# A change to a kernel

A Trainium2 kernel in raw Bass. Each change is traced through the code before it is run; then its result is given, and at the end why.

## The inputs

From the reference program:

~~~python
kernel_name = 'mk_cond_seq_d2_seqx_r2_d5aec8'
~~~

The reference program's inputs, by name, type and shape:

~~~text
x: float32 [2, 2048, 512]
cond_1024: float32 [2, 512]
mask_BxSxSx11_ik0: int32 [2, 2048, 2048, 11]
L0_cond_W_self: float32 [512, 1024]
L0_cond_b_self: float32 [512]
L0_cond_w_bias: float32 [11]
L0_cond_b_bias: float32 []
L0_cond_Wq: float32 [2, 512, 512]
L0_cond_bq: float32 [2, 512]
L0_cond_Wk: float32 [2, 512, 512]
L0_cond_bk: float32 [2, 512]
L0_cond_Wout: float32 [2, 16, 32, 512]
L0_cond_bout: float32 [2, 512]
L1_cond_Wqkv: float32 [512, 1536]
L1_cond_bqkv: float32 [1536]
L1_cond_Wproj: float32 [512, 512]
L1_cond_bproj: float32 [512]
L1_cond_W1: float32 [512, 2048]
L1_cond_b1: float32 [2048]
L1_cond_W2: float32 [2048, 512]
L1_cond_b2: float32 [512]
L1_cond_Wt: float32 [512, 3072]
L1_cond_bt: float32 [3072]
L1_cond_g1: float32 [512]
L1_cond_be1: float32 [512]
L1_cond_g2: float32 [512]
L1_cond_be2: float32 [512]
~~~

## The kernel

This version passes the check below. Parts that the changes do not touch are left out, as marked.

~~~python
import concourse.bass as bass
from concourse import mybir
from contextlib import ExitStack
import numpy as np
F32 = mybir.dt.float32
F32R = mybir.dt.float32r
I32 = mybir.dt.int32
ALU = mybir.AluOpType
ACT = mybir.ActivationFunctionType
AX = mybir.AxisListType
P = 128
B = 2
S = 2048
# ... lines 14 to 26 left out
EPS = 1e-5
# ... lines 28 to 50 left out
def steps(eng, sem, first=0):
    count = [0]
    def link(ins):
        count[0] += 1
        ins.then_inc(sem, 1)
        eng.wait_ge(sem, first + count[0])
    return link
def raw(ap):
    return ap.bitcast(F32)
class Mem:
    def __init__(self, nc, ctx, tag):
        self.nc, self.ctx, self.tag, self.used = nc, ctx, tag, []
    def sb(self, name, shape, dt=F32, side=None):
        return self.ctx.enter_context(self.nc.sbuf_tensor(f"{self.tag}_{name}", shape, dt, side=side))
    def ps(self, name, shape=(P, 512), dt=F32):
        return self.ctx.enter_context(self.nc.psum_tensor(f"{self.tag}_{name}", list(shape), dt))
    def sem(self, name):
        self.used.append(self.nc.alloc_semaphore(f"{self.tag}_{name}"))
        return self.used[-1]
# ... lines 70 to 72 left out
    def retire(self):
        self.nc.clear_and_free_semaphores(self.used)
        self.nc.all_engine_barrier()
    def sems(self, name, n):
        return [self.sem(f"{name}{i}") for i in range(n)]
def setup_phase(nc, io, keep):
    with ExitStack() as ctx:
# ... lines 80 to 114 left out
        ld_t = m.sems("ld_t", 3)
# ... lines 116 to 124 left out
        dv = m.sem("dv")
# ... lines 126 to 209 left out
        def _(pool):
# ... lines 211 to 220 left out
            for b in range(B):
                pool.wait_ge(w1_ready, B)
                nc.gpsimd.tensor_tensor(LW[:, 1, b, :, 0:D], WsT[:, 0:DC, :], LW[:, 0, b, :, 0:D], ALU.subtract).then_inc(w1_ready, 1)
        @block.vector
        def _(dve):
            link = steps(dve, dv)
            dve.wait_ge(ld_small, 16 * 6)
            dve.wait_ge(e_ready, 1)
            link(nc.vector.tensor_scalar_add(e_cond[:], e_cond[:], 1.0))
            link(nc.vector.reciprocal(e_cond[:], e_cond[:]))
            dve.wait_ge(cleared, 4)
            silu_v = pads[:, SILU:SILU + DC, 0:B]
            nc.vector.tensor_tensor(silu_v, cond_v, e_cond[:].rearrange("p (c b) -> p c b", b=B), ALU.mult).then_inc(silu_ready, 1)
# ... lines 234 to 245 left out
            for j in range(DC):
                cq = pads[:, CQ + j * B:CQ + (j + 1) * B, 0].unsqueeze(2).to_broadcast([P, B, NONGT])
                last = nc.vector.tensor_tensor(qnz[:, j], nz[:].rearrange("p (b m) -> p b m", b=B), cq, ALU.mult)
            link(last)
            for j in range(DC):
                last = nc.vector.scalar_tensor_tensor(sf20[:, j, :, 0:NONGT], turned_a[:, j, B:2 * B, 0:NONGT], col("b_self", j),
                                                      qnz[:, j], ALU.add, ALU.add)
# ... lines 253 to 257 left out
            for d in range(2):
                bk = col("bk", d * DC, DC).unsqueeze(2).unsqueeze(3).to_broadcast([P, DC, B, NONGT])
                last = nc.vector.tensor_tensor(kt[:, d].rearrange("p j (b m) -> p j b m", b=B), turned_k[:, d, :, :, 0:NONGT], bk, ALU.add)
            link(last)
            dve.wait_ge(cleared, 8)
            for r in range(HPC):
                dst = Kblk[r * HD:(r + 1) * HD, :, :, :, r * NONGT:(r + 1) * NONGT].rearrange("p d j b m -> p (d j) b m")
                src = kt[r * HD:(r + 1) * HD].rearrange("p d j (b m) -> p (d j) b m", m=NONGT)
                last = nc.vector.tensor_scalar(dst, src, SCALE, None, ALU.mult)
# ... lines 267 to 277 left out
            nc.vector.tensor_tensor(gates[64:64 + B, 0, :], pb[6][64:64 + B, :], gates[64:64 + B, 0, :], ALU.add).then_inc(gate_ready, 1)
            dve.wait_ge(row_hi, 1)
            nc.vector.tensor_tensor(row_parts[0:64, 1, part(0)], rows_a[0:64, :], row_parts[0:64, 0, part(0)], ALU.subtract)
            dve.wait_ge(row_hi, 2)
            nc.vector.tensor_tensor(row_parts[64:P, 1, part(0)], pb[5][64:P, :], row_parts[64:P, 0, part(0)], ALU.subtract).then_inc(parts_ready, 1)
            for n in (1, 2):
                dve.wait_ge(row_hi, n + 2)
                nc.vector.tensor_tensor(row_parts[:, 1, part(n)], pb[n][:, 0:width(n)], row_parts[:, 0, part(n)], ALU.subtract).then_inc(parts_ready, 1)
            dve.wait_ge(mod_done, 2)
            nc.vector.tensor_copy(mod_rows[1][0:96, :], pb[7][0:96, :]).then_inc(mod_read, 1)
            nc.vector.tensor_tensor(gates[64:64 + B, 1, :], pb[7][64:64 + B, :], gates[64:64 + B, 1, :], ALU.add).then_inc(gate_ready, 1)
            def column(n):
# ... lines 290 to 293 left out
                return nc.vector.tensor_scalar(tp[:, n, :], src, cols[:, bt + ch:bt + ch + 1], None, ALU.add)
            def per_chunk(ap):
                return ap.unsqueeze(2).to_broadcast([P, B, S // 512, DC])
            def modulation(k):
# ... lines 298 to 301 left out
                link(nc.vector.tensor_scalar_add(scale1[:, k], scale, 1.0))
                link(nc.vector.tensor_tensor(moda[:, k], scale1[:, k], g, ALU.mult))
                link(nc.vector.tensor_tensor(modb[:, k], scale1[:, k], be, ALU.mult))
                link(nc.vector.tensor_tensor(modb[:, k], modb[:, k], shift, ALU.add))
# ... lines 306 to 308 left out
            for b in range(B):
                for d in range(2):
                    for ic in range(DC):
                        dve.wait_ge(h_hi, n + 1)
                        at = slice(D + d * HM, D + (d + 1) * HM)
                        nc.vector.tensor_tensor(LW[:, 1, b, ic, at], pb[6 + n % 2][:, 0:HM], LW[:, 0, b, ic, at], ALU.subtract).then_inc(h_lo, 1)
# ... lines 315 to 317 left out
                        if n % 8 == 7:
                            link(last)
# ... lines 320 to 414 left out
def graph_phase(nc, io, keep):
    with ExitStack() as ctx:
        m = Mem(nc, ctx, "gat")
        NT = B * S // P
# ... lines 419 to 427 left out
        mf = [m.sb(f"mf{i}", [P, MW]) for i in range(2)]
        mw = [m.sb(f"mw{i}", [P, MW]) for i in range(2)]
        zeros = m.sb("zeros", [P, 1, 1])
        n4 = [m.sb(f"n4{i}", [P, P], F32R) for i in range(2)]
        count = m.sb("count", [P, 2 * NONGT])
        vb = m.sb("vb", [P, 2 * NONGT])
        neg = m.sb("neg", [P, 2 * NONGT])
        open_ = m.sb("open", [P, 2 * NONGT])
        bias = m.sb("bias", [P, 2 * NONGT])
        aff = m.sb("aff", [P, 2, HM])
        prob = m.sb("prob", [P, 2, HM])
        top = m.sb("top", [P, 2 * H])
        total = m.sb("total", [P, 2 * H])
        wT = m.sb("wT", [GM, 2, DC * P])
        p_aff = m.ps("p_aff", [P, 2, 512])
        p_sf = [m.ps(f"p_sf{i}") for i in range(2)]
        p_wT = m.ps("p_wT", [P, 2, 512])
        p_n = m.ps("p_n")
# ... lines 446 to 452 stand in the diff
        sf_done, w_ready, wT_done, wT_ready, att_done, x1_ready, mask_read, dv, terms = [
            m.sem(x) for x in ("sf_done", "w_ready", "wT_done", "wT_ready", "att_done", "x1_ready", "mask_read", "dv", "terms")]
        NPIECE = DC * 3
# ... lines 456 to 462 stand in the diff
            for t in range(NT):
                body(t, t % 2, t // NB, t % NB)
        def piece(n):
            return n // 3, slice(n % 3 * D, (n % 3 + 1) * D)
        @block.sync
        def _(sp):
            def load(t, s, b, tb):
                sp.dma_start(xT[s][:], xT_v[:, :, b, bass.ds(tb * P, P)]).then_inc(loaded[s], 16)
                sp.dma_start(msk[s][:], io["mask"][bass.ds(t * P, P), :]).then_inc(loaded[s], 16)
            def load_row(t):
                if t >= 5:
                    sp.wait_ge(stored[(t - 5) % 2], (t - 5) // 2 * 16 + 16)
                sp.dma_start(xrow[t % 5][:], io["x"][t * P:(t + 1) * P, :]).then_inc(row_loaded[t % 5], 16)
            def store(t, s):
                sp.wait_ge(x1_ready, t + 1)
                sp.dma_start(io["x1_d"][bass.ds(t * P, P), :], xrow[t % 5][:]).then_inc(stored[s], 16)
            for t in range(2):
                load(t, t, 0, t)
# ... lines 481 to 483 left out
            def body(t, s, b, tb):
# ... lines 485 to 487 left out
                    load(t + 2, s, b, tb + 2)
                elif b + 1 < B:
                    load(t + 2, s, b + 1, tb + 2 - NB)
                if at_least(t, 1):
                    store(t - 1, 1 - s)
                    if t + 3 < NT:
                        load_row(t + 3)
                if W_LOAD <= t < W_LOAD + NPIECE:
                    c, at = piece(t - W_LOAD)
                    sp.dma_start(stage[:, c, at], io["Wqkv"][c * P:(c + 1) * P, at]).then_inc(w_loaded[t - W_LOAD], 16)
                if X_LOAD <= t < X_LOAD + 8:
                    k, nt = divmod(t - X_LOAD, 4)
                    if t == X_LOAD:
                        sp.wait_ge(w_lo, NPIECE)
                        for x in stored:
                            sp.wait_ge(x, 16 * 4)
                    src = io["x1_d"][(k * 4 + nt) * P:(k * 4 + nt + 1) * P, :]
                    sp.dma_start(x_rows[k][:, nt, :], src).then_inc(first_x[k], 16)
# ... lines 506 to 512 stand in the diff
            nc.gpsimd.memset(zeros[:], 0.0).then_inc(ones_ready, 1)
            for k in range(2):
                nc.gpsimd.memset(raw(n4[k][:]), 0.0).then_inc(ones_ready, 1)
            pool.wait_ge(ones_ready, 3)
            def mask_terms(t):
                pool.wait_ge(mask_read, t + 1)
                if t >= 1:
                    pool.wait_ge(sub_ready, t)
                nc.gpsimd.tensor_scalar(open_[:], count[:], 0.0, None, ALU.is_gt).then_inc(terms, 1)
                nc.gpsimd.tensor_scalar(neg[:], count[:], 0.0, NEG, ALU.is_le, ALU.mult).then_inc(terms, 1)
                pool.wait_ge(terms, t * 4 + 2)
                nc.gpsimd.tensor_tensor(neg[:], vb[:], neg[:], ALU.add).then_inc(terms, 1)
                pool.wait_ge(terms, t * 4 + 3)
                nc.gpsimd.tensor_scalar(bias[:], neg[:], keep["bb"][:], None, ALU.add).then_inc(terms, 1)
            def body(t, s, b, tb):
                pool.wait_ge(loaded[s], (t - s) * 16 + 32)
                if at_least(t, 2):
                    pool.wait_ge(sf_done, t - 1)
                if at_least(t, 2):
                    pool.wait_ge(mask_read, t - 1)
                nc.gpsimd.tensor_tensor(xs[s][:, 0], xT[s][:], zeros[:].to_broadcast([P, DC, P]), ALU.add).then_inc(x_part, 1)
                nc.gpsimd.tensor_copy(mf[s][:], msk[s][:]).then_inc(mask_part, 1)
                pool.wait_ge(x_part, t + 1)
                nc.gpsimd.tensor_tensor(xs[s][:, 1], xT[s][:], xs[s][:, 0], ALU.subtract).then_inc(x_split, 1)
                if t >= 1:
                    mask_terms(t - 1)
                pool.wait_ge(mask_part, t + 1)
                nc.gpsimd.tensor_tensor(mw[s][:], mf[s][:], keep["wl_bc"][:], ALU.mult).then_inc(mask_ready, 1)
                if W_LOW <= t < W_LOW + NPIECE:
                    c, at = piece(t - W_LOW)
                    pool.wait_ge(w_hi, t - W_LOW + 1)
                    nc.gpsimd.tensor_tensor(W[:, 1, c, at], stage[:, c, at], W[:, 0, c, at], ALU.subtract).then_inc(w_lo, 1)
            per_batch(pool, body)
            mask_terms(NT - 1)
        @block.scalar
        def _(act):
            def row_sum(t):
                act.wait_ge(row_loaded[t % 5], (t // 5 + 1) * 16)
                if t >= 2:
                    act.wait_ge(n_done, t - 1)
                if t >= 1:
                    act.wait_ge(sums_ready, t)
                nc.scalar.activation(unused[:], xrow[t % 5][:], ACT.Identity, accum_out=sums[t % 2][:]).then_inc(sums_ready, 1)
            row_sum(0)
            row_sum(1)
# ... lines 558 to 563 stand in the diff
                nc.scalar.activation(wT[:], p_wT[0:GM], ACT.Identity).then_inc(wT_ready, 1)
                if t + 2 < NT:
                    row_sum(t + 2)
                if W_HIGH <= t < W_HIGH + NPIECE:
                    c, at = piece(t - W_HIGH)
                    act.wait_ge(w_loaded[t - W_HIGH], 16)
                    nc.scalar.activation(W[:, 0, c, at], stage[:, c, at], ACT.Identity).then_inc(w_hi, 1)
            per_batch(act, body)
        @block.vector
        def _(dve):
            NL = 4
            def mask_sums(t, s):
                dve.wait_ge(mask_ready, t + 1)
                if t >= 1:
                    dve.wait_ge(terms, t * 4)
                nc.vector.tensor_reduce(count[:], mf[s][:].rearrange("p (k l) -> p k l", l=L), AX.X, ALU.add)
                nc.vector.tensor_reduce(vb[:], mw[s][:].rearrange("p (k l) -> p k l", l=L), AX.X, ALU.add).then_inc(mask_read, 1)
            def row_flags(t, s):
                dve.wait_ge(n_done, t + 1)
# ... lines 583 to 587 left out
            def rest(t, s):
# ... lines 589 to 591 left out
                nc.vector.scalar_tensor_tensor(xrow[t % 5][:], p_sf[s][:], 0.0, xrow[t % 5][:], ALU.max, ALU.add).then_inc(x1_ready, 1)
            mask_sums(0, 0)
            row_flags(0, 0)
            def body(t, s, b, tb):
                link = steps(dve, dv, t * NL)
# ... lines 597 to 599 left out
                    return ap.rearrange("p (d h) -> p d h", d=2).unsqueeze(3).to_broadcast([P, 2, H, NONGT])
                a4 = aff[:].rearrange("p d (h m) -> p d h m", m=NONGT)
                dve.wait_ge(aff_done, t + 1)
                dve.wait_ge(terms, t * 4 + 4)
                if at_least(t, 1):
                    dve.wait_ge(exp_ready, t)
                nc.vector.tensor_tensor(a4, p_aff[:, :, 0:HM].rearrange("p d (h m) -> p d h m", m=NONGT),
                                        heads(open_[:]), ALU.mult).then_inc(aff_read, 1)
                dve.wait_ge(aff_read, t + 1)
                link(nc.vector.tensor_tensor(a4, a4, heads(bias[:]), ALU.add))
                link(nc.vector.tensor_reduce(top[:], aff[:].rearrange("p d (h m) -> p (d h) m", m=NONGT), AX.X, ALU.max))
                nc.vector.tensor_tensor(a4, a4, of_head(top[:]), ALU.subtract).then_inc(sub_ready, 1)
                if before(t, NT - 1):
                    mask_sums(t + 1, 1 - s)
                    row_flags(t + 1, 1 - s)
                p4 = prob[:].rearrange("p d (h m) -> p d h m", m=NONGT)
                dve.wait_ge(exp_ready, t + 1)
                link(nc.vector.tensor_reduce(total[:], prob[:].rearrange("p d (h m) -> p (d h) m", m=NONGT), AX.X, ALU.add))
                link(nc.vector.reciprocal(total[:], total[:]))
# ... lines 619 to 625 stand in the diff
            pe.wait_ge(ones_ready, 3)
            def row_sums(t, s):
                pe.wait_ge(sums_ready, t + 1)
                if t >= 1:
                    pe.wait_ge(n_ready, t)
                nc.tensor.matmul(p_n[:, 0:P], sums[s][:].to_broadcast([P, P]), ident[:], start=True, stop=True).then_inc(n_done, 1)
            def scores(t, s, b):
                pe.wait_ge(x_split, t + 1)
                if at_least(t, 1):
                    pe.wait_ge(aff_read, t)
                outs = [(p_aff[:, d, 0:HM], slice(D + d * HM, D + (d + 1) * HM)) for d in range(2)]
                for k, w in PASSES:
                    for c in range(DC):
                        for o, at in outs:
                            nc.tensor.matmul(o, xs[s][:, k, c, :], LW[:, w, b, c, at], start=(k + w + c == 0), stop=False)
                pe.wait_ge(n_ready, t + 1)
                for o, at in outs:
                    last = nc.tensor.matmul(o, n4[s][:], r4[:, b, at], start=False, stop=True)
# ... lines 644 to 655 left out
            def body(t, s, b, tb):
# ... lines 657 to 675 left out
                if before(t, NT - 2):
                    row_sums(t + 2, s)
            per_batch(pe, body)
def norm_rows(nc, dve, link, x, stats, mv, rstd, tmp, var_ready, root_ready, n):
    ve, r = tmp[:, 0:4], rstd[:]
    for nt in range(3):
        last = nc.vector.bn_stats(stats[:, nt, :], x[:, nt, :])
    link(last)
    nc.vector.bn_stats(stats[:, 3, :], x[:, 3, :])
    for nt in range(3):
        last = nc.vector.bn_aggr(mv[:, nt, :], stats[:, nt, :])
    link(last)
    nc.vector.tensor_scalar_add(ve[:, 0:3], mv[:, 0:3, 1], EPS)
    link(nc.vector.bn_aggr(mv[:, 3, :], stats[:, 3, :]))
    nc.vector.tensor_scalar_add(ve[:, 3:4], mv[:, 3:4, 1], EPS).then_inc(var_ready, 1)
    dve.wait_ge(root_ready, n + 1)
    link(nc.vector.reciprocal(r, tmp[:, 4:8]))
    link(nc.vector.tensor_tensor(tmp[:, 8:12], r, r, ALU.mult))
    link(nc.vector.tensor_tensor(tmp[:, 8:12], tmp[:, 8:12], ve, ALU.mult))
    link(nc.vector.tensor_scalar(tmp[:, 8:12], tmp[:, 8:12], -0.5, 1.5, ALU.mult, ALU.add))
    link(nc.vector.tensor_tensor(r, r, tmp[:, 8:12], ALU.mult))
NORM_LINKS = 8
def qkv_phase(nc, io, keep):
    with ExitStack() as ctx:
        m = Mem(nc, ctx, "qkv")
        NCH = B * S // 512
        cols, ident, modA, modB = keep["cols"], keep["ident"], keep["modA"], keep["modB"]
        W, xr, xn = keep["q_W"], keep["q_x"], keep["q_xn"]
        bv = m.sb("bv", [P, D])
        rows = keep["VB"][:].rearrange("p b d j n -> p (b d j) n").rearrange("p (k j) n -> p k (j n)", k=4)
        th, vs = [rows[:, 0], rows[:, 1]], [rows[:, 2], rows[:, 3]]
        flat = keep["LW"][:].rearrange("p k b c n -> p (k b c n)")
# ... lines 708 to 715 stand in the diff
        pM = [m.ps(f"pM{i}") for i in range(2)]
        b_loaded = m.sem("b_loaded")
        x_loaded, q_stored, v_stored = m.sems("x_loaded", 2), m.sems("q_stored", 4), m.sems("v_stored", 2)
        var_ready, root_ready, xn_ready, tr_done, h_hi, h_lo = [
            m.sem(x) for x in ("var_ready", "root_ready", "xn_ready", "tr_done", "h_hi", "h_lo")]
        q_done, q_hi, q_lo, v_done, v_ready, dv, stats_done = [
            m.sem(x) for x in ("q_done", "q_hi", "q_lo", "v_done", "v_ready", "dv", "stats_done")]
        aggr_done = m.sem("aggr_done")
        first_q, first_k, first_mx = keep["a_q"], keep["a_k"], keep["a_mx"]
        heads_loaded, m_done, m_read = m.sem("heads_loaded"), m.sem("m_done"), m.sem("m_read")
        top_ready, nm_hi, top_rows, ones_ready = [m.sem(x) for x in ("top_ready", "nm_hi", "top_rows", "ones_ready")]
        block = m.block()
        ORDER = [("q", 0), ("q", 1), ("v", 0), ("q", 2), ("q", 3), ("h", 0), ("v", 1), ("h", 1), ("q", 4), ("h", 2), ("q", 5),
                 ("h", 3), ("v", 2), ("q", 6), ("q", 7), ("v", 3)]
        NM, AHEAD = 64, 24
        USES = [(0, q) for q in range(NM)] + [(1, 0), (1, 1), "turn"] + [(1, q) for q in range(2, AHEAD)]
        TURN = USES.index("turn")
        HEADS = NCH // B
# ... lines 734 to 737 left out
        k_v = io["qk_d"][1].rearrange("a (g h p) n -> a g p h n", h=2, p=HD)[:, 0]
        def maxima_behind(i, e):
            if (i, e) not in SLOTS:
                return range(0)
            at = SLOTS.index((i, e))
            return range(at * len(USES) // len(SLOTS), (at + 1) * len(USES) // len(SLOTS))
        x_v = io["x1_d"].rearrange("(n p) d -> p n d", p=P)
        @block.sync
        def _(sp):
            def load(i, s):
                sp.dma_start(xr[s], x_v[:, bass.ds(i * 4, 4), :]).then_inc(x_loaded[s], 16)
            sp.dma_start(bv[:], io["rows"][5:6, :].to_broadcast([P, D])).then_inc(b_loaded, 16)
            def load_heads(i):
                at = slice(i * 512, (i + 1) * 512)
                for x in (q_stored[0], q_stored[1], q_stored[2], q_stored[3]):
                    sp.wait_ge(x, 16 * 2 * (i + 1))
                for r in range(3):
                    sp.dma_start(raw(first_q[r * HD:(r + 1) * HD, :, at]), q_v[(0, 0, 1)[r], :, :, at]).then_inc(heads_loaded, 16)
# ... lines 756 to 762 stand in the diff
                        load_heads(i - 1)
                    if kind == "q":
                        sp.wait_ge(q_lo, i * 8 + j + 1)
                        dst = io["qk_d"][j // 4, :, (j % 4) * P:(j % 4 + 1) * P, bass.ds(i * 512, 512)]
                        sp.dma_start(dst.rearrange("a p n -> p a n"), raw(qs[j % 4])).then_inc(q_stored[j % 4], 16)
                    elif kind == "v":
                        sp.wait_ge(v_ready, i * 4 + j + 1)
                        sp.dma_start(io["v_d"][bass.ds(i * 512 + j * P, P), :], vs[j % 2]).then_inc(v_stored[j % 2], 16)
                    if TURN in maxima_behind(i, e):
                        sp.wait_ge(m_read, TURN + 1)
                        for w in range(2):
                            for h in range(2):
                                row = first_q[3 * HD + w:3 * HD + w + 1, h, 0:S // 2]
                                sp.dma_start(raw(row).rearrange("a (t n) -> a t n", n=P), raw(nm[h * 8:(h + 1) * 8, w, :])).then_inc(top_rows, 16)
            for i in range(NCH):
                body(i, i % 2)
            for x in q_stored:
                sp.wait_ge(x, 16 * 2 * NCH)
            for x in v_stored:
                sp.wait_ge(x, 16 * 2 * NCH)
            sp.wait_ge(top_rows, 64)
# ... lines 784 to 794 stand in the diff
                if c >= 2 or at_least(i, 1):
                    act.wait_ge(h_lo, i * 4 + c - 1)
                if c == 0 and at_least(i, 2):
                    act.wait_ge(v_done, i * 4 - 4)
# ... lines 799 to 805 stand in the diff
                for e, (kind, j) in enumerate(ORDER):
                    if e == 2 and before(i, NCH - 1):
                        root(i + 1)
                    if kind == "q":
                        n = i * 8 + j
                        act.wait_ge(q_done, n + 1)
                        if j >= 2 or at_least(i, 1):
                            act.wait_ge(q_lo, n - 1)
                        if j >= 4 or at_least(i, 1):
                            act.wait_ge(q_stored[j % 4], (i * 2 + j // 4) * 16)
                        bias = cols[:, COLS["bqk"][0] + j:COLS["bqk"][0] + j + 1]
                        nc.scalar.activation(tq[j % 2][:], pq[n % 3][:], ACT.Identity, bias=bias)
                        nc.scalar.activation(qs[j % 4][:, 0, :], pq[n % 3][:], ACT.Identity, bias=bias).then_inc(q_hi, 1)
                    elif kind == "h" and before(i, NCH - 1):
                        h_parts(i + 1, 1 - s, j)
            for i in range(NCH):
                body(i, i % 2)
        @block.vector
        def _(dve):
            def row_stats(i, s, rows):
                if at_least(i, 2) and rows[0] == 0:
                    dve.wait_ge(x_loaded[s], (i - s) * 8)
# ... lines 828 to 843 stand in the diff
                link(nc.vector.tensor_scalar(t, t, -0.5, 1.5, ALU.mult, ALU.add))
                link(nc.vector.tensor_tensor(r, r, t, ALU.mult))
            def normal(i, s, rows):
                if at_least(i, 1) and rows[0] == 0:
                    dve.wait_ge(tr_done, i * 4)
                for nt in rows:
                    nc.vector.tensor_scalar(xn[:, nt, :], xr[s][:, nt, :], mv[:, nt, 0:1], rstd[:, nt:nt + 1],
                                            ALU.subtract, ALU.mult).then_inc(xn_ready, 1)
            def norm_behind(e, i, s):
                if e == 0:
                    row_stats(i, s, (0, 1))
                elif e == 1:
                    row_stats(i, s, (2, 3))
                    variances(i)
                elif e == 2:
                    factors(i)
                    normal(i, s, (0, 1))
                elif e == 3:
                    normal(i, s, (2, 3))
            def maximum(at):
                dve.wait_ge(m_done, at + 1)
                if at == TURN:
                    turned = pM[at % 2][0:S // P, 0:P]
                    nc.vector.tensor_copy(nm[:, 0, :], turned).then_inc(nm_hi, 1)
                    dve.wait_ge(nm_hi, 1)
                    nc.vector.tensor_tensor(nm[:, 1, :], turned, nm[:, 0, :], ALU.subtract).then_inc(m_read, 1)
                    return
                half, q = USES[at]
                if (half, q) == (1, 0):
                    dve.wait_ge(top_ready, 1)
                nc.vector.tensor_reduce(first_mx[:, q // 4, q % 4:q % 4 + 1], pM[at % 2][:], AX.X, ALU.max).then_inc(m_read, 1)
                if at == NM - 1:
                    dve.wait_ge(m_read, NM)
                    nc.vector.tensor_reduce(top[:], first_mx[:], AX.X, ALU.max, negate=True).then_inc(top_ready, 1)
# ... lines 878 to 885 stand in the diff
            def body(i, s):
                for e, (kind, j) in enumerate(ORDER):
                    if kind == "q":
                        dve.wait_ge(q_hi, i * 8 + j + 1)
                        nc.vector.tensor_tensor(qs[j % 4][:, 1, :], tq[j % 2][:], qs[j % 4][:, 0, :], ALU.subtract).then_inc(q_lo, 1)
                    elif kind == "h":
                        if before(i, NCH - 1):
                            h_low(i + 1, 1 - s, j)
                    else:
                        dve.wait_ge(v_done, i * 4 + j + 1)
                        if j >= 2 or at_least(i, 1):
                            dve.wait_ge(v_stored[j % 2], (i * 2 + j // 2) * 16)
                        nc.vector.tensor_tensor(vs[j % 2], pv[:], bv[:], ALU.add).then_inc(v_ready, 1)
                    for q in maxima_behind(i, e):
                        maximum(q)
                    if before(i, NCH - 1):
                        norm_behind(e, i + 1, 1 - s)
            for i in range(NCH):
                body(i, i % 2)
# ... lines 905 to 912 stand in the diff
                    last = nc.tensor.transpose(pT[c % 2][:, nt * P:(nt + 1) * P], xn[:, nt, c * P:(c + 1) * P], ident[:])
                last.then_inc(tr_done, 1)
            for c in range(DC):
                transposes(0, c)
            def maximum(at):
                if at == 0:
                    pe.wait_ge(heads_loaded, 6 * HEADS * 16)
                if at >= 2:
                    pe.wait_ge(m_read, at - 1)
                if at == TURN:
                    pe.wait_ge(top_ready, 1)
                    nc.tensor.transpose(pM[at % 2][0:S // P, 0:P], top[:], ident[:]).then_inc(m_done, 1)
                    return
                half, q = USES[at]
                h, t, mc = q // 32, half * 8 + q // 4 % 8, q % 4
                nc.tensor.matmul(pM[at % 2][:], first_q[0:3 * HD, h, t * P:(t + 1) * P], first_k[0:3 * HD, h, mc * 512:(mc + 1) * 512],
                                 start=True, stop=True).then_inc(m_done, 1)
            def body(i, s):
# ... lines 931 to 961 left out
def attention_phase(nc, io, keep):
    with ExitStack() as ctx:
# ... lines 964 to 997 left out
        loaded, v_loaded, o_stored = m.sems("loaded", U), m.sems("v_loaded", 2), m.sem("o_stored")
# ... lines 999 to 1002 left out
        top_rows = m.sems("top_rows", U)
        first_sent, sent = m.sems("first_sent", 2), m.sems("sent", 2)
# ... lines 1005 to 1131 left out
        def _(pool):
# ... lines 1133 to 1140 left out
            def send(n, i, j):
# ... lines 1142 to 1147 left out
                nc.gpsimd.dma_start(gathered[i][:], prob[step % PR][:], accum_op=ALU.add).then_inc(sent[i], 16)
            def split(n):
# ... lines 1150 to 1154 left out
                nc.gpsimd.tensor_tensor(inv[:, 1, :], rec[:], inv[:, 0, :], ALU.subtract).then_inc(inverted, 1)
            for g in range(NG):
                for half in range(2):
                    n = g * 2 + half
                    for i in range(1, NA + 1):
# ... lines 1160 to 1171 left out
                        nc.gpsimd.tensor_tensor(acc[half][:], old[:], new[:], ALU.add).then_inc(added, 1)
# ... lines 1173 to 1237 left out
        def _(dve):
# ... lines 1239 to 1248 left out
            def parts(n):
# ... lines 1250 to 1256 left out
                nc.vector.tensor_tensor(nm[:, 1, :], turned, nm[:, 0, :], ALU.subtract).then_inc(m_read, 1)
            def invert(n):
# ... lines 1259 to 1261 left out
                nc.vector.reciprocal(rec[:], packed[:]).then_inc(rec_ready, 1)
# ... lines 1263 to 1351 left out
def proj_phase(nc, io, keep):
    with ExitStack() as ctx:
        m = Mem(nc, ctx, "prj")
        NCH = B * S // 512
# ... lines 1356 to 1369 left out
        of = [keep["p_of"], m.sb("of1", [P, DC, 512])]
        ht = [m.sb(f"ht{i}", [P, 512]) for i in range(4)]
        stats, mv = m.sb("stats", [P, 4, 6]), m.sb("mv", [P, 4, 2])
        rstd, tmp, shift = m.sb("rstd", [P, 4]), m.sb("tmp", [P, 8]), m.sb("shift", [P, 4])
# ... lines 1374 to 1379 left out
        o_loaded, z_loaded, x_loaded = m.sems("o_loaded", 2), m.sems("z_loaded", 2), m.sems("x_loaded", 2)
        ones_ready, bias_split, b_stored = m.sem("ones_ready"), m.sem("bias_split"), m.sem("b_stored")
        x_stored, h_stored = m.sems("x_stored", 2), m.sems("h_stored", 4)
        var_ready, root_ready, xn_ready, tr_done, h_ready, o_hi, o_lo = [
            m.sem(x) for x in ("var_ready", "root_ready", "xn_ready", "tr_done", "h_ready", "o_hi", "o_lo")]
        p_done, x2_ready, stats_done, dv, o_scaled, rows_ready, bias_ready = [
            m.sem(x) for x in ("p_done", "x2_ready", "stats_done", "dv", "o_scaled", "rows_ready", "bias_ready")]
# ... lines 1387 to 1429 left out
        def _(act):
# ... lines 1431 to 1446 left out
            def root(i):
                act.wait_ge(var_ready, i + 1)
                nc.scalar.activation(tmp[:, 4:8], tmp[:, 0:4], ACT.Sqrt).then_inc(root_ready, 1)
            def normal(i, s):
# ... lines 1451 to 1453 left out
                for nt in range(4):
                    nc.scalar.activation(xn[:, nt, :], x2[s][:, nt, :], ACT.Identity, bias=shift[:, nt:nt + 1],
                                         scale=rstd[:, nt:nt + 1]).then_inc(xn_ready, 1)
# ... lines 1457 to 1464 left out
            root(0)
            normal(0, 0)
            for i in range(NCH):
# ... lines 1468 to 1481 left out
                if i + 1 < NCH:
                    root(i + 1)
# ... lines 1484 to 1487 left out
        def _(pool):
            def low(i, s, c):
                pool.wait_ge(o_hi, i * DC + c + 1)
                nc.gpsimd.tensor_tensor(os_[s][:, 1, c, :], of[s][:, c, :], os_[s][:, 0, c, :], ALU.subtract).then_inc(o_lo, 1)
# ... lines 1492 to 1498 left out
            def body(i, s):
# ... lines 1500 to 1502 left out
                if i == 0:
                    pool.wait_ge(w_lo, DC)
                    nc.gpsimd.tensor_tensor(scaled[:], stage[:], gate[1][:].unsqueeze(1).to_broadcast([P, DC, D]), ALU.mult).then_inc(late_scaled, 1)
                if i == 2:
                    pool.wait_ge(late_hi, 1)
                    nc.gpsimd.tensor_tensor(W[1][:, 1], scaled[:], W[1][:, 0], ALU.subtract).then_inc(late_w, 1)
# ... lines 1509 to 1511 left out
        def _(dve):
            def scale(i, s, c, factor):
# ... lines 1514 to 1516 left out
                nc.vector.tensor_tensor(of[s][:, c, :], of[s][:, c, :], factor[:], ALU.mult).then_inc(o_scaled, 1)
            for c in range(DC):
                scale(0, 0, c, pp[c])
            for c in range(DC):
                nc.vector.tensor_tensor(scaled[:, c, :], stage[:, c, :], gate[0][:], ALU.mult).then_inc(w_scaled, 1)
            for c in range(DC):
                dve.wait_ge(w_hi, c + 1)
                nc.vector.tensor_tensor(W[0][:, 1, c, :], scaled[:, c, :], W[0][:, 0, c, :], ALU.subtract).then_inc(w_lo, 1)
            for b in range(B):
                nc.vector.tensor_tensor(bias_row[:, b, :], bp[0:1, :], gate[b][0:1, :], ALU.mult).then_inc(bias_ready, 1)
# ... lines 1527 to 1529 left out
            for b in range(B):
                dve.wait_ge(bias_ready, B + b + 1)
                nc.vector.tensor_tensor(bias_lo[:, b, :], bias_row[:, b, :], bias_hi[:, b, :], ALU.subtract).then_inc(bias_split, 1)
            def body(i, s):
                link = steps(dve, dv, i * 6)
                for nt in range(4):
# ... lines 1536 to 1542 left out
                    nc.vector.tensor_tensor(row, pp[nt][:], xr[s][:, nt, :], ALU.add).then_inc(x2_ready, 1)
# ... lines 1544 to 1546 left out
                    nc.vector.bn_stats(stats[:, nt, :], row).then_inc(stats_done, 1)
                    dve.wait_ge(stats_done, n + 1)
                    last = nc.vector.bn_aggr(mv[:, nt, :], stats[:, nt, :])
                link(last)
                ve, r, rp, t = tmp[:, 0:4], rstd[:], pr[:, 0:4], pr[:, 4:8]
                nc.vector.tensor_scalar_add(ve, mv[:, :, 1], EPS).then_inc(var_ready, 1)
                dve.wait_ge(root_ready, i + 1)
                if at_least(i, 1):
                    dve.wait_ge(xn_ready, i * 4)
                nc.vector.reciprocal(r, tmp[:, 4:8])
                link(nc.vector.reciprocal(rp, tmp[:, 4:8]))
                link(nc.vector.tensor_tensor(t, rp, r, ALU.mult))
                link(nc.vector.tensor_tensor(t, t, ve, ALU.mult))
                link(nc.vector.tensor_scalar(t, t, -0.5, 1.5, ALU.mult, ALU.add))
                link(nc.vector.tensor_tensor(rp, t, r, ALU.mult))
                nc.vector.tensor_copy(r, rp)
                nc.vector.scalar_tensor_tensor(shift[:], rp, -1.0, mv[:, :, 0], ALU.mult, ALU.mult).then_inc(rows_ready, 1)
# ... lines 1564 to 1566 left out
        def _(pe):
# ... lines 1568 to 1596 left out
            def turn(i, c):
                if c == 0:
                    pe.wait_ge(xn_ready, i * 4 + 4)
# ... lines 1600 to 1630 left out
def mlp_phase(nc, io, keep):
    with ExitStack() as ctx:
        m = Mem(nc, ctx, "mlp")
        NCH = B * S // 512
# ... lines 1635 to 1647 left out
        w_loaded, w_hi, w_lo = m.sems("w_loaded", 2), m.sem("w_hi"), m.sem("w_lo")
        h_loaded, x_loaded, g_loaded, stored = m.sems("h_loaded", 2), m.sems("x_loaded", 2), m.sems("g_loaded", 2), m.sems("stored", 4)
# ... lines 1650 to 1663 left out
        def _(sp):
# ... lines 1665 to 1685 left out
            def body(i, s):
# ... lines 1687 to 1692 left out
                for nt in range(4):
                    sp.wait_ge(y_ready, i * 4 + nt + 1)
                    sp.dma_start(io["out"][bass.ds(i * 512 + nt * P, P), :], y[nt][:]).then_inc(stored[nt], 16)
# ... lines 1696 to 1698 left out
            for x in stored:
# ... lines 1700 to 1737 left out
        def _(pool):
            def body(i, s):
                for c in range(DC):
                    pool.wait_ge(h_hi, i * 4 + c + 1)
                    nc.gpsimd.tensor_tensor(hs[s][:, 1, c, :], hf[c % 2][:], hs[s][:, 0, c, :], ALU.subtract).then_inc(h_lo, 1)
            tiles(pool, NCH, 2, body)
        @block.vector
        def _(dve):
            def split_low(n):
                dve.wait_ge(w_hi, n + 1)
                nc.vector.tensor_tensor(piece(n)(1), xr[n % 2][:], piece(n)(0), ALU.subtract).then_inc(w_lo, 1)
            split_low(0)
            split_low(1)
            def low(n, j):
                dve.wait_ge(u_hi, n + 1)
                nc.vector.tensor_tensor(us[j % 2][:, 1, :], tu[j % 2][:], us[j % 2][:, 0, :], ALU.subtract).then_inc(u_lo, 1)
            def outputs(i, s):
                dve.wait_ge(x_loaded[s], (i - s) * 8 + 16)
                dve.wait_ge(g_loaded[s], (i - s) * 8 + 16)
                for nt in range(4):
                    dve.wait_ge(a_done, i * 4 + nt + 1)
                    if at_least(i, 1):
                        dve.wait_ge(stored[nt], i * 16)
                    nc.vector.tensor_tensor(y[nt][:], pa[nt][:], b2[:], ALU.add).then_inc(a_read, 1)
                for nt in range(4):
                    dve.wait_ge(a_read, i * 4 + nt + 1)
                    nc.vector.tensor_tensor(y[nt][:], y[nt][:], gate[s][:], ALU.mult).then_inc(gated, 1)
                for nt in range(4):
                    dve.wait_ge(gated, i * 4 + nt + 1)
                    nc.vector.tensor_tensor(y[nt][:], y[nt][:], xr[s][:, nt, :], ALU.add).then_inc(y_ready, 1)
# ... lines 1768 to 1813 left out
def build(nc, io, upto=9):
    for name, shape, dt in [("x1_d", (B * S, D), F32), ("gate_d", (2, B * S // 512, D), F32),
                            ("qk_d", (2, 2, D, B * S), F32), ("v_d", (B * S, D), F32),
                            ("o_d", (D, B * S), F32), ("z_d", (2, H, B * S), F32), ("x2_d", (B * S, D), F32), ("h2_d", (D, B * S), F32)]:
        io[name] = nc.dram_tensor(name, shape, dt, kind="Internal").ap()
    with ExitStack() as ctx:
        m = Mem(nc, ctx, "keep")
        keep = {"cols": m.sb("cols", [P, NCOLS]), "ident": m.sb("ident", [P, P]),
                "modA": m.sb("modA", [P, 2, B * S // 512 * DC]), "modB": m.sb("modB", [P, 2, B * S // 512 * DC])}
        with ExitStack() as early:
            e = Mem(nc, early, "graph")
            keep["floor4"] = e.sb("floor4", [4, 1])
            keep["wl_bc"] = e.sb("wl_bc", [P, 2 * NONGT * L])
            keep["bb"] = e.sb("bb", [P, 1])
            keep["LW"] = e.sb("LW", [P, 2, B, DC, D + 2 * HM], F32R)
            keep["VB"] = e.sb("VB", [P, B, 2, DC, P])
            keep["r4"] = e.sb("r4", [P, B, D + 2 * HM], F32R)
            setup_phase(nc, io, keep)
            keep["q_W"] = e.sb("W", [P, 2, DC, 3 * D], F32R)
# ... lines 1833 to 1838 stand in the diff
            keep["a_q"], keep["a_k"] = [h.sb(x, [P, 2, S], F32R, side="right") for x in ("q", "k")]
            keep["a_mx"] = h.sb("mx", [P, S // P, 4], side="right")
            if upto > 1:
                qkv_phase(nc, io, keep)
        with ExitStack() as early:
            e = Mem(nc, early, "proj_early")
            keep["p_stage"] = e.sb("stage", [P, DC, D])
            keep["p_bp"] = e.sb("bp", [P, D])
            keep["p_gate"] = [e.sb(f"gate{b}", [P, D]) for b in range(B)]
            keep["p_of"] = e.sb("of", [P, DC, 512])
            keep["p_z_heads"] = e.sb("z_heads", [P, 2, 512], F32R)
            keep["p_zt"], keep["p_heads_r"] = keep["p_z_heads"][:, 0, :], keep["p_z_heads"][:, 1, :]
            keep["p_heads"] = e.sb("heads", [P, D])
            if upto > 2:
                attention_phase(nc, io, keep)
            heads.close()
            if upto > 3:
                proj_phase(nc, io, keep)
            if upto > 4:
# ... lines 1858 to 1895 left out
~~~

## The check

Each version is built for the chip and then run in the instruction-level simulator with its race detector on. The run must end, and the outputs must be finite and agree with the reference within bounds. A version can fail by a data race, a semaphore race, a deadlock, NaN or inf, wrong values, a read of memory that it has not written, or a refusal by the build. The simulator fills memory that was never written with NaN and refuses most reads of bytes that still belong to an earlier tile.

## Change 1, to the kernel above

~~~diff
--- before.py
+++ after.py
@@ -446,7 +446,9 @@
         ones_ready = m.sem("ones_ready")
         loaded = m.sems("loaded", 2)
         row_loaded, sums_ready = m.sems("row_loaded", 5), m.sem("sums_ready")
-        stored = m.sems("stored", 2)
+        stored = keep["x1_stored"]
+        var_ready, root_ready = m.sem("var_ready"), m.sem("root_ready")
+        stats, mv, rstd, tmp = keep["q_stats"], keep["q_mv"], keep["q_rstd"], keep["q_tmp"]
         x_split, x_part, mask_ready, mask_part = [m.sem(x) for x in ("x_split", "x_part", "mask_ready", "mask_part")]
         n_done, n_ready, aff_done, aff_read, sub_ready, exp_ready = [
             m.sem(x) for x in ("n_done", "n_ready", "aff_done", "aff_read", "sub_ready", "exp_ready")]
@@ -456,7 +458,8 @@
         w_loaded, w_hi, w_lo = m.sems("w_loaded", NPIECE), m.sem("w_hi"), m.sem("w_lo")
         stage, W, x_rows = keep["q_stage"], keep["q_W"], keep["q_x"]
         first_x = m.sems("first_x", 2)
-        W_LOAD, W_HIGH, W_LOW, X_LOAD = 3, 6, 8, 22
+        W_LOAD, W_HIGH, W_LOW, X_LOAD, FIRST_ROWS = 3, 6, 8, 21, 26
+        rows_seen = m.sem("rows_seen")
         block = m.block()
         xT_v = io["xT"].rearrange("b (c p) n -> p c b n", p=P)
         def per_batch(eng, body):
@@ -506,7 +509,6 @@
             per_batch(sp, body)
             store(NT - 1, 1)
             for s in range(2):
-                sp.wait_ge(stored[s], 16 * NT // 2)
                 sp.wait_ge(first_x[s], 16 * 4)
         @block.gpsimd
         def _(pool):
@@ -558,6 +560,9 @@
             def body(t, s, b, tb):
                 act.wait_ge(sub_ready, t + 1)
                 nc.scalar.activation(prob[:], aff[:], ACT.Exp).then_inc(exp_ready, 1)
+                if t == NT - 1:
+                    act.wait_ge(var_ready, 1)
+                    nc.scalar.activation(tmp[:, 4:8], tmp[:, 0:4], ACT.Sqrt).then_inc(root_ready, 1)
                 act.wait_ge(wT_done, t + 1)
                 if at_least(t, 1):
                     act.wait_ge(att_done, t)
@@ -619,7 +624,30 @@
                 nc.vector.tensor_tensor(p4, p4, of_head(total[:]), ALU.mult).then_inc(w_ready, 1)
                 if at_least(t, 1):
                     rest(t - 1, 1 - s)
+                if FIRST_ROWS <= t < FIRST_ROWS + 4:
+                    nt = t - FIRST_ROWS
+                    if nt == 0:
+                        dve.wait_ge(first_x[0], 16 * 4)
+                    nc.vector.bn_stats(stats[:, nt, :], x_rows[0][:, nt, :]).then_inc(rows_seen, 1)
+                if t == FIRST_ROWS + 4:
+                    dve.wait_ge(rows_seen, 4)
+                    for nt in range(4):
+                        last = nc.vector.bn_aggr(mv[:, nt, :], stats[:, nt, :])
+                    last.then_inc(rows_seen, 1)
+                    dve.wait_ge(rows_seen, 5)
+                    nc.vector.tensor_scalar_add(tmp[:, 0:4], mv[:, :, 1], EPS).then_inc(var_ready, 1)
             per_batch(dve, body)
+            dve.wait_ge(root_ready, 1)
+            r, f = rstd[:], tmp[:, 8:12]
+            link = steps(dve, rows_seen, 5)
+            link(nc.vector.reciprocal(r, tmp[:, 4:8]))
+            link(nc.vector.tensor_tensor(f, r, r, ALU.mult))
+            link(nc.vector.tensor_tensor(f, f, tmp[:, 0:4], ALU.mult))
+            link(nc.vector.tensor_scalar(f, f, -0.5, 1.5, ALU.mult, ALU.add))
+            link(nc.vector.tensor_tensor(r, r, f, ALU.mult))
+            for nt in range(4):
+                nc.vector.tensor_scalar(keep["q_xn"][:, nt, :], x_rows[0][:, nt, :], mv[:, nt, 0:1], rstd[:, nt:nt + 1],
+                                        ALU.subtract, ALU.mult)
             rest(NT - 1, 1)
         @block.tensor
         def _(pe):
@@ -708,8 +736,9 @@
         hs = [flat[:, i * 4096:(i + 1) * 4096].rearrange("p (k c n) -> p k c n", k=2, c=DC) for i in range(2)]
         tq = [m.sb(f"tq{i}", [P, 512]) for i in range(2)]
         qs = [flat[:, 8192 + i * 1024:8192 + (i + 1) * 1024].rearrange("p (k n) -> p k n", k=2) for i in range(4)]
-        stats, mv = m.sb("stats", [P, 4, 6]), m.sb("mv", [P, 4, 2])
-        rstd, tmp = m.sb("rstd", [P, 4]), m.sb("tmp", [P, 12])
+        stats, mv, rstd, tmp = keep["q_stats"], keep["q_mv"], keep["q_rstd"], keep["q_tmp"]
+        x1_stored = keep["x1_stored"]
+        m.used += x1_stored
         pT = [m.ps(f"pT{i}") for i in range(2)]
         pq = [m.ps(f"pq{i}") for i in range(3)]
         pv = m.ps("pv")
@@ -756,7 +785,11 @@
                     sp.dma_start(raw(first_k[r * HD:(r + 1) * HD, :, at]), k_v[(0, 1, 0)[r], :, :, at]).then_inc(heads_loaded, 16)
             def body(i, s):
                 if before(i, NCH - 2):
-                    sp.wait_ge(xn_ready, i * 4 + 4)
+                    if i >= 1:
+                        sp.wait_ge(xn_ready, i * 4)
+                    if i == 0:
+                        for x in x1_stored:
+                            sp.wait_ge(x, 16 * NCH * 2)
                     load(i + 2, s)
                 for e, (kind, j) in enumerate(ORDER):
                     if e == 3 and 1 <= i <= HEADS:
@@ -784,11 +817,13 @@
             sp.wait_ge(ones_ready, 1)
         @block.gpsimd
         def _(pool):
+            for x in x1_stored:
+                pool.wait_ge(x, 16 * NCH * 2)
             nc.gpsimd.memset(raw(first_k[3 * HD:3 * HD + 2]), 1.0).then_inc(ones_ready, 1)
         @block.scalar
         def _(act):
             def root(i):
-                act.wait_ge(var_ready, i + 1)
+                act.wait_ge(var_ready, i)
                 nc.scalar.activation(tmp[:, 4:8], tmp[:, 0:4], ACT.Sqrt).then_inc(root_ready, 1)
             def h_parts(i, s, c):
                 act.wait_ge(tr_done, i * 4 + c + 1)
@@ -799,7 +834,6 @@
                 a, b = modA[:, 0, bass.ds(i * DC + c, 1)], modB[:, 0, bass.ds(i * DC + c, 1)]
                 nc.scalar.activation(th[c % 2], pT[c % 2][:], ACT.Identity, bias=b, scale=a)
                 nc.scalar.activation(hs[s][:, 0, c, :], pT[c % 2][:], ACT.Identity, bias=b, scale=a).then_inc(h_hi, 1)
-            root(0)
             for c in range(DC):
                 h_parts(0, 0, c)
             def body(i, s):
@@ -828,16 +862,16 @@
                 for nt in rows:
                     nc.vector.bn_stats(stats[:, nt, :], xr[s][:, nt, :]).then_inc(stats_done, 1)
             def variances(i):
-                dve.wait_ge(stats_done, i * 4 + 4)
+                dve.wait_ge(stats_done, i * 4)
                 for nt in range(4):
                     last = nc.vector.bn_aggr(mv[:, nt, :], stats[:, nt, :])
                 last.then_inc(aggr_done, 1)
-                dve.wait_ge(aggr_done, i + 1)
+                dve.wait_ge(aggr_done, i)
                 nc.vector.tensor_scalar_add(tmp[:, 0:4], mv[:, :, 1], EPS).then_inc(var_ready, 1)
             def factors(i):
-                link = steps(dve, dv, i * 5)
+                link = steps(dve, dv, (i - 1) * 5)
                 r, t = rstd[:], tmp[:, 8:12]
-                dve.wait_ge(root_ready, i + 1)
+                dve.wait_ge(root_ready, i)
                 link(nc.vector.reciprocal(r, tmp[:, 4:8]))
                 link(nc.vector.tensor_tensor(t, r, r, ALU.mult))
                 link(nc.vector.tensor_tensor(t, t, tmp[:, 0:4], ALU.mult))
@@ -878,8 +912,6 @@
             def h_low(i, s, c):
                 dve.wait_ge(h_hi, i * 4 + c + 1)
                 nc.vector.tensor_tensor(hs[s][:, 1, c, :], th[c % 2], hs[s][:, 0, c, :], ALU.subtract).then_inc(h_lo, 1)
-            for e in range(4):
-                norm_behind(e, 0, 0)
             for c in range(DC):
                 h_low(0, 0, c)
             dve.wait_ge(b_loaded, 16)
@@ -905,8 +937,8 @@
         @block.tensor
         def _(pe):
             def transposes(i, c):
-                if c == 0:
-                    pe.wait_ge(xn_ready, i * 4 + 4)
+                if c == 0 and i >= 1:
+                    pe.wait_ge(xn_ready, i * 4)
                 if c >= 2 or at_least(i, 1):
                     pe.wait_ge(h_hi, i * 4 + c - 1)
                 for nt in range(4):
@@ -1833,6 +1865,9 @@
             keep["q_stage"] = e.sb("stage", [P, DC, 3 * D])
             rows = keep["q_stage"][:].rearrange("p c n -> p (c n)").rearrange("p (k n d) -> p k n d", k=3, d=D)
             keep["q_x"], keep["q_xn"] = [rows[:, 0], rows[:, 1]], rows[:, 2]
+            keep["q_stats"], keep["q_mv"] = e.sb("stats", [P, 4, 6]), e.sb("mv", [P, 4, 2])
+            keep["q_rstd"], keep["q_tmp"] = e.sb("rstd", [P, 4]), e.sb("tmp", [P, 12])
+            keep["x1_stored"] = [nc.alloc_semaphore(f"x1_stored{i}") for i in range(2)]
             graph_phase(nc, io, keep)
             heads = ExitStack()
             h = Mem(nc, heads, "heads")
~~~

### Trace

**Step 1. Hunks in order.**
- Graph: `stored` becomes `keep["x1_stored"]`. New `var_ready`, `root_ready`, `rows_seen`. `stats`, `mv`, `rstd`, `tmp` come from `keep`.
- `X_LOAD` goes from 22 to 21; `FIRST_ROWS = 26`.
- The final `stored` wait in SP is removed.
- ACT: a Sqrt at `t == NT - 1`.
- DVE: bn_stats at t=26..29, aggregation at t=30, then factors and `q_xn` after the loop.
- QKV: statistics buffers shared; `m.used += x1_stored`; waits on `x1_stored` in SP and Pool; counts of `xn_ready`, `var_ready`, `stats_done`, `aggr_done`, `root_ready`, `dv` shifted; chunk 0's normalisation removed.
- Build: four small buffers and two semaphores.

**Step 2. X loads one trip earlier.** NT = 32 (`t // NB` gives batches of 16). At t=21 SP waits `w_lo >= 12`. Pool makes the twelfth at t = 8+11 = 19, needing `w_hi` 12 from ACT at t=17 and the mask load for 19, which SP issued at t=17. Nothing there needs SP's body 21, so no cycle forms. The wait `stored >= 64` comes after `load_row(23)` at t=20, which waited `stored[0] >= 18//2*16+16 = 160` with ten stores issued, and after `load_row(24)`, which waited `stored[1] >= 160`, again all ten. Rows 0..7 are in DRAM. Loads at t=21..24 fill `x_rows[0]`, and 25..28 fill `x_rows[1]`.

**Step 3. bn_stats in the graph phase.** At t=26 DVE waits `first_x[0] >= 64`, the full sum of the four loads. SP issues the fourth at t=24, after `store(23)`, which needs `x1_ready` 24 from `rest(23)` in DVE's body 24. DVE is past that. The four bn_stats raise `rows_seen` to 4; t=30 waits for 4, aggregates, and the last aggregation raises it to 5. ScalarE and VectorE queues are strict FIFO by the Trainium skill's PSUM page, and the wait on the last aggregation covers the three before it. The VectorE page's warning about stale same-engine reads is met by `dve.wait_ge(rows_seen, 5)`.

**Step 4. Sqrt handshake.** ACT at t=31 waits `sub_ready` 32, gives `exp_ready` 32, then waits `var_ready` 1. DVE gave that at t=30. DVE leaves the loop needing wT-related work only through the usual waits; it then waits `root_ready` 1. ACT reaches Sqrt before its `wT_done` wait, so the two engines do not block each other. `tmp[:, 0:4]` is written by DVE and `4:8` by ACT before anyone reads them.

**Step 5. Link counts.** `steps(dve, rows_seen, 5)` waits for 6, 7, 8, 9, 10 after one increment each. No other engine increments `rows_seen`. `rstd` is complete before the four normalising instructions. They use `[P,1]` scalars `mv` and `rstd`, both fp32.

**Step 6. Does `q_xn` overwrite live staging?** `q_xn` is `rows[:, 2]`, floats 4096..6143 of `q_stage`, which held pieces c=2 and c=3 of the weights. Readers are ACT (`w_hi`) and Pool (`w_lo`), Pool behind ACT through `w_hi`. SP waited `w_lo >= 12` before the x loads, and DVE waited for `first_x[0]`. That chain orders every staging read before the DVE write.

**Step 7. Who orders `q_xn` against the transposes?** PE now takes no wait for i=0. The normalising instructions have no increment of their own. Behind them on DVE is `rest(NT - 1, 1)`, whose last instruction increments `x1_ready` to 32. SP waits for that in `store(31, 1)`, and the phase boundary holds `all_engine_barrier()` in `retire`. FIFO completion on DVE puts `q_xn` before it.

**Step 8. QKV counters.** Chunk 1: `stats_done` wait 4 after four fresh increments; `aggr_done` wait 1; `var_ready` wait 1; `root_ready` wait 1; links from (1-1)*5 = 0. `xn_ready` then goes 1..4, and PE waits 4 for chunk 1. Chunk 4: 16, 4, 4, 4, base 15. Chunk 7: 28, 7, 7, 7, base 30. `tr_done` still counts chunk 0, so `normal(1)` waiting 4 remains right. SP at i=1 loads chunk 3 into `xr[1]` after `xn_ready >= 4`, exactly chunk 1's reads. At i=5 it waits 20, chunk 5's reads. At i=0 chunk 0's reads ended in the graph phase.

**Step 9. The carried semaphores.** Each of `x1_stored` receives 16 stores, 256. Both new waits ask 16*8*2 = 256. They are absent from graph's `used`, so the graph retire does not clear them; QKV's retire clears them after SP and Pool have waited. DRAM reads of x1 rows from 8 up sit behind the SP wait.

**Step 10. In-flight stores and reused SBUF.** Removing SP's wait leaves stores 28..31 possibly reading `xrow` when graph's buffers are freed (`load_row(31)` at t=28 waited store 26 only; store 27 was issued ahead of the last x load, which SP waits for through `first_x[1]`). Which QKV writes can land there? `first_k` memset is behind Pool's new wait. `load_heads` follows SP's wait at i=0. `first_mx`, `top` and `nm` follow `heads_loaded`. `hs`, `qs`, `th`, `vs` live in `LW` and `VB`; `stats` and the rest now live in `keep`.

That leaves `bv`, loaded by SP at once, and `tq[0..1]`, written by ACT without such a wait. They take the first 2 KiB and the next 4 KiB of the region that graph's first buffers used. Graph's first allocations are in left-out lines 419-427. `xT` alone is two buffers of [P, DC, P], 4 KiB, which would cover `bv` and `tq[0]`; whether the 2 KiB for `tq[1]` meet `xs`, `msk` or `xrow` is not printed. If `xrow` lies there, it is a data race. This does not close on the printed lines.

**Step 11. Space and legality.** The four buffers add 96+32+16+48 = 192 bytes to graph; QKV's own sum does not change. The full total cannot be formed. The added instructions are those QKV already ran, on fp32 SBUF operands. PSUM is untouched. In QKV, DVE's first writes to `stats` follow the graph reads on the same engine and across a barrier.

**Step 12. Weighing.** Every printed counter, handshake and staging reuse agrees. The riskiest access is the unguarded `bv`/`tq` write over memory whose store reads may be outstanding; for `tq` only hidden placement decides it, while the guarded `first_k` memset and moved `stats` buffers cover the other early writers. The forecast is a pass, with a data race as the main alternative.

Verdict before the run: it passes the check (chance of passing: 70 in 100).

### Result

The version passed the check. It also gave the right result on a Trainium2 chip.

## Why change 1 passed

A near version failed with a data race:

~~~text
RaceCondition: Single-core race (core 0)
WRITE(heads_k) without proper synchronization with prior op READ(gat_xrow0) that updates x1_stored0 to 256, but this WRITE only waited on x1_stored0 >= 224 since its last clear or decrement (96 increments before that are not counted). The prior op is SDMA packets on HWDGE queue of SP (qSPDynamicHW) engines 0,1,2,3,4,5,6,7,8,9,10,11,12,13,14,15 (#195 on engine 0).
[cut]
~~~

From that version to this one:

~~~diff
--- before.py
+++ after.py
@@ -788,5 +788,5 @@
                     if i >= 1:
                         sp.wait_ge(xn_ready, i * 4)
-                    if i + 2 == NCH - 1:
+                    if i == 0:
                         for x in x1_stored:
                             sp.wait_ge(x, 16 * NCH * 2)
@@ -818,4 +818,6 @@
         @block.gpsimd
         def _(pool):
+            for x in x1_stored:
+                pool.wait_ge(x, 16 * NCH * 2)
             nc.gpsimd.memset(raw(first_k[3 * HD:3 * HD + 2]), 1.0).then_inc(ones_ready, 1)
         @block.scalar
~~~

The weak place is the removed end-of-graph wait on `stored`. SP's last waits there come from `load_row`: row 31 asks `stored[0] >= 224` and row 30 asks `stored[1] >= 208`. That leaves stores 28 to 31 possibly still reading `xrow`; store 27 was issued ahead of the last x load on the same queue, and SP waits for that load through `first_x[1]`. Store 30 reads `xrow[0]` and takes `x1_stored0` from 240 to 256.

The near version's message names that read of `gat_xrow0`, and a write of `heads_k` ordered only behind 224. The writer is likely Pool's memset of `first_k[3 * HD:3 * HD + 2]`, which there had no wait. SP's `load_heads(0)` at i=1 also writes `first_k`, ahead of the near version's wait at i=5, so the message alone does not exclude it.

This version covers both. Pool waits `x, 16 * NCH * 2` = 256 before the memset, and SP waits the same at i=0, before every `load_heads`.

The rule is in the message: the write must be synchronized with the read, here by a wait for the increment made by the read. The skill's DMA page agrees that only the full completion count shows a DMA is done.

The trace in hindsight. The forecast was right. Step 10 decided it: it found stores 28 to 31 outstanding, and it closed the memset by Pool's wait and `load_heads` by SP's wait at i=0. That is the fault the near version shows. 

Step 10 left `bv` and `tq` open because their placement against `xrow` depends on left-out allocations. The clean run settles that doubt for the checker in this layout; no printed line orders the `tq` writes. Step 7 also rests on graph's call of `retire`, which is not printed. The run settles the shifted counters of step 8 and the space total left open in step 11.

To carry over. When a phase's final wait on DMA stores is moved into the next phase, list the stores not covered by the last earlier wait. Then check on each engine that the full-count wait, or another order that covers these stores, precedes its first write to the SBUF they read and its first load of the DRAM rows they write.
